# A change to a kernel

A Trainium2 kernel in Tile for eight cores. Each change is traced through the code before it is run; then its result is given, and at the end why.

## The inputs

From the reference program:

~~~python
kernel_name = 'mk_seq_postln_d1_jaxref_r8_f0c93c'
~~~

The reference program's inputs, by name, type and shape, before any split over the cores:

~~~text
L0_attn_x: bfloat16 [8, 512, 256]
L0_attn_Wq: bfloat16 [16, 256, 16]
L0_attn_bq: bfloat16 [16, 16]
L0_attn_Wk: bfloat16 [16, 256, 16]
L0_attn_bk: bfloat16 [16, 16]
L0_attn_Wv: bfloat16 [16, 256, 16]
L0_attn_bv: bfloat16 [16, 16]
L0_attn_Wo: bfloat16 [256, 256]
L0_attn_bo: bfloat16 [256]
L0_ffn_gate_w: bfloat16 [256, 768]
L0_ffn_up_w: bfloat16 [256, 768]
L0_ffn_down_w: bfloat16 [768, 256]
L0_ffn_gate_scale: bfloat16 [768]
L0_ffn_up_scale: bfloat16 [768]
L0_ffn_down_scale: bfloat16 [256]
~~~

## The kernel

This version passes the check below. Lines that stand in the diff are not repeated here, as marked.

~~~python
from concourse import mybir
import concourse.bass as bass
from concourse.masks import make_identity
F32 = mybir.dt.float32
BF = mybir.dt.bfloat16
I32 = mybir.dt.int32
U16 = mybir.dt.uint16
ALU = mybir.AluOpType
ACT = mybir.ActivationFunctionType
# ... lines 10 to 15 stand in the diff
        "L0_attn_x": (ALL, None, None),
        "L0_ffn_gate_w": ("hbm", ("core_a", "core_b")),
        "L0_ffn_up_w": ("hbm", ("core_a", "core_b")),
        "L0_ffn_down_w": (None, ALL),
        "L0_ffn_gate_scale": (("core_a", "core_b"),),
        "L0_ffn_up_scale": (("core_a", "core_b"),),
        "L0_ffn_down_scale": (ALL,),
# ... lines 23 to 44 stand in the diff
        freed_by = {}
        for n, o in ops.items():
# ... lines 47 to 55 stand in the diff
            for d in o["deps"]:
                if d not in end:
                    return None
                t = max(t, end[d] + (self.HOP if o["eng"] != "none" else 0))
            need = {}
            for tag, key in o["acq"]:
                i = len(allocs[tag]) + need.get(tag, 0) - self.caps[tag]
                need[tag] = need.get(tag, 0) + 1
                if i >= 0:
                    if i >= len(allocs[tag]):
                        return None
                    for f in freed_by[allocs[tag][i]]:
                        if f not in end:
                            return None
                        t = max(t, end[f] + self.HOP)
            return t
        todo = list(ops)
        while todo:
            cand = {}
            for n in todo:
                t = earliest(n)
                if t is not None:
                    cand.setdefault(ops[n]["eng"], []).append((t, n))
            assert cand, [n for n in todo][:12]
            eng = min(cand, key=lambda e: min(cand[e])[0])
            t0 = min(cand[eng])[0]
            best = max(
                (c for c in cand[eng] if c[0] <= t0 + 0.1),
                key=lambda c: prio[c[1]] + ops[c[1]]["bias"] - 2.0 * (c[0] - t0)
                + (0.3 if ops[c[1]]["mode"] == mode.get(eng) else 0.0),
# ... lines 86 to 123 stand in the diff
        return ps_s.tile([128, 2, 512], F32, name=name, tag="s")
    def gtile(shape, dt, name):
        return ps_g.tile(shape, dt, name=name, tag="g")
    ident = cp.tile([128, 128], BF, name="ident")
    make_identity(nc, ident[:])
    pidx = cp.tile([128, 1], I32, name="pidx")
    nc.gpsimd.iota(pidx[:], [[0, 1]], base=0, channel_multiplier=1)
    xs = cp.tile([128, 4, 256], BF, name="xs")
    xin = ins["L0_attn_x"][0].rearrange("(b p) c -> p b c", p=128)
    wq, wk, wv = (cp.tile([128, 16, 2, 16], BF, name="w" + n) for n in "qkv")
    win = {n: ins["L0_attn_W" + n].rearrange("h (p j) d -> p h j d", j=2) for n in "qkv"}
    nc.sync.dma_start(out=xs[:, 0, :], in_=xin[:, 0, :])
    nc.scalar.dma_start(out=wq[:], in_=win["q"])
    nc.sync.dma_start(out=wk[:], in_=win["k"])
    nc.scalar.dma_start(out=xs[:, 1:4, :], in_=xin[:, 1:4, :])
    nc.sync.dma_start(out=wv[:], in_=win["v"])
    bqk = cp.tile([128, 2, 2], BF, name="bqk")
    for i, n in enumerate("qk"):
        nc.gpsimd.dma_start(
            out=bqk[:, i, :], in_=ins["L0_attn_b" + n].rearrange("(m h) d -> (h d) m", m=2)
        )
    mine = cp.tile([128, NW], BF, name="mine")
    nc.sync.dma_start(out=mine[:, 0:192], in_=ins["L0_ffn_gate_w"][:, :])
    nc.sync.dma_start(out=mine[:, 192:384], in_=ins["L0_ffn_up_w"][:, :])
    dw = ins["L0_ffn_down_w"].rearrange("(q r) o -> r q o", r=192)
    dm = mine[:, 384:576].rearrange("p (k o) -> p k o", k=6)
    nc.sync.dma_start(out=dm[:, 0:4, :], in_=dw[0:128])
    for e in range(2):
        nc.sync.dma_start(out=dm[64 * e : 64 * e + 64, 4:6, :], in_=dw[128:192, e::2, :])
    scl = cp.tile([128, NW], BF, name="scl")
    for n, lo, rep, w in (("gate", 0, 1, 192), ("up", 192, 1, 192), ("down", 384, 6, 32)):
        s = ins[f"L0_ffn_{n}_scale"]
        nc.sync.dma_start(
            out=scl[:, lo : lo + rep * w].rearrange("p (c i) -> p c i", c=rep),
            in_=s[:].unsqueeze(0).unsqueeze(0).broadcast_to([128, rep, w]),
        )
    bvo = cp.tile([128, 2, 256], BF, name="bvo")
    nc.gpsimd.dma_start(
        out=bvo[:, 0, :],
        in_=ins["L0_attn_bv"].rearrange("h d -> (h d)").unsqueeze(0).broadcast_to([128, 256]),
    )
    nc.gpsimd.dma_start(out=bvo[:, 1, :], in_=ins["L0_attn_bo"][:].unsqueeze(0).broadcast_to([128, 256]))
    wo = cp.tile([128, 2, 256], BF, name="wo")
    nc.sync.dma_start(out=wo[:], in_=ins["L0_attn_Wo"].rearrange("(k p) o -> p k o", p=128))
    junk = cp.tile([128, 256], BF, name="junk")
    nc.vector.memset(junk[:], 1.0)
    nhalf = cp.tile([128, 1], F32, name="nhalf")
    nc.vector.memset(nhalf[:], -0.5)
    vx = cp.tile([128, 4, 16, 17], BF, name="vx")
    nc.vector.memset(vx[:, :, :, 16:17], 1.0)
    pbit = cp.tile([128, 1], I32, name="pbit")
    nc.vector.tensor_single_scalar(pbit[:], pidx[:], 16, ALU.bitwise_and)
# ... lines 176 to 186 stand in the diff
    xT = cp.tile([128, 2, 512], BF, name="xT")
    wqj = cp.tile([128, 2, 16, 16], BF, name="wqj")
    wkj = cp.tile([128, 2, 16, 16], BF, name="wkj")
    qT = cp.tile([128, 2, 512], BF, name="qT")
    kT = cp.tile([128, 2, 2, 512], BF, name="kT")
    kb = cp.tile([128, 2, 2], F32, name="kb")
    xb = cp.tile([128, 4, 256], F32, name="xb")
    def f_kb():
        for e in range(2):
            nc.vector.tensor_scalar(kb[:, e, :], bqk[:, 1, :], hmask[:, e : e + 1], None, ALU.mult)
    add("kb", "DVE", 0.14, ["Lbqk"], f_kb)
    for j in range(2):
        add(f"wqj{j}", "DVE", 0.135, ["Lwq"], lambda j=j: nc.vector.tensor_copy(wqj[:, j], wq[:, :, j, :]))
        add(f"wkj{j}", "DVE", 0.135, ["Lwk"], lambda j=j: nc.vector.tensor_copy(wkj[:, j], wk[:, :, j, :]))
    def f_xt(b):
        tp = T["xt", b] = gtile([128, 2, 128], BF, "tpx")
        for j in range(2):
            nc.tensor.transpose(tp[:, j, :], xs[:, b, j::2], ident[:])
# ... lines 205 to 211 stand in the diff
                    p[:, m, :], lhsT=w[:, j, 8 * m : 8 * m + 8, :], rhs=xT[:, j, b * 128 : b * 128 + 128],
                    start=(j == 0), stop=(j == 1),
# ... lines 214 to 220 stand in the diff
        kp = T["kp", b]
        if e == 1 and b < 2:
            for m in range(2):
                nc.scalar.activation(
                    kT[:, e, m, b * 128 : b * 128 + 128], kp[:, m, :], ACT.Identity,
                    bias=kb[:, e, m : m + 1], scale=hmask[:, e : e + 1],
# ... lines 227 to 233 stand in the diff
        p = T["vp", b] = gtile([128, 256], F32, "vp")
        for j in range(2):
            nc.tensor.matmul(
                p[:], lhsT=xT[:, j, b * 128 : b * 128 + 128], rhs=wv[:, :, j, :],
                start=(j == 0), stop=(j == 1),
            )
    def f_ve(b):
        nc.vector.tensor_tensor(
            vx[:, b, :, 0:16], T["vp", b][:].rearrange("p (h d) -> p h d", d=16),
            bvo[:, 0, :].rearrange("p (h d) -> p h d", d=16), ALU.add,
# ... lines 244 to 263 stand in the diff
    wov = cp.tile([128, NW], BF, name="wov")
    wsc = cp.tile([128, NW], BF, name="wsc")
    wf = cp.tile([128, 8, NW], BF, name="wf")
    wc = cp.tile([128, 2, 2, 2, 128], BF, name="wc")
    magf = mag[:].bitcast(BF)
    add("z0", "DVE", 0.22, ["Lmine"], lambda: nc.vector.tensor_single_scalar(
        mag[:], mine[:].bitcast(U16), 0x7F80, ALU.bitwise_and))
    add("z1", "DVE", 0.22, ["z0"], lambda: nc.vector.tensor_scalar(
        mag[:], mag[:], float(0x3C80), float(0x0A40), ALU.max, ALU.add))
    add("z2", "DVE", 0.66, ["z1"], lambda: nc.vector.tensor_tensor(wr[:], mine[:], magf, ALU.add))
    add("z3", "DVE", 0.66, ["z2"], lambda: nc.vector.tensor_tensor(w8[:], wr[:], magf, ALU.subtract))
    add("z4", "DVE", 0.2, ["z3"], lambda: nc.vector.tensor_scalar(
        wov[:], w8[:], OVF, 1.0 / OVF, ALU.mult, ALU.mult))
    add("z5", "DVE", 0.35, ["z4", "Lscl"], lambda: nc.vector.tensor_tensor(wsc[:], wov[:], scl[:], ALU.mult))
    def gather(dst, src):
        with tc.collective(replica_groups=group, shared_outs=[dst], sems=1) as cc:
            (recv,) = cc.sems
            inc = cc.remote_dma_broadcast_einops(dst, src, remote_sem=recv, repeat="R p f -> S p R f")
            cc.wait_inc(recv, inc, acquire=[dst])
    add("zg", "Pool", 0.4, ["z5"], lambda: gather(wf[:], wsc[:]))
    add("zw", "none", 4.6, ["zg"])
    def f_wc(v):
        for j in range(2):
            lo = 192 * v + 128
            nc.vector.tensor_copy(
                wc[:, v, :, j, :].rearrange("p c (e i) -> p c e i", e=2),
                wf[:, 4 * j : 4 * j + 4, lo : lo + 64].rearrange("p (e c) i -> p c e i", c=2),
            )
    for v in range(2):
        add(f"wc{v}", "DVE", 0.4, ["zw"], lambda v=v: f_wc(v))
    def wgu(v, k, c):
        if k < 4:
            return wf[:, 2 * k + c, 192 * v : 192 * v + 128]
        return wc[:, v, c, k - 4, :]
    rl = cp.tile([128, 4, 16], F32, name="rl")
    pairs = []
    pairs.append((0, [[[0, 1, 8, 9], [2, 3, 10, 11]], [[4, 5, 12, 13], [6, 7, 14, 15]]]))
    for m in range(2):
        pairs.append((1, [[[8 * m + 4 * g, 8 * m + 4 * g + 1], [8 * m + 4 * g + 2, 8 * m + 4 * g + 3]]
                          for g in range(2)]))
    for tb in (2, 3):
        for m in range(2):
            for e in range(2):
                pairs.append((tb, [[[8 * m + 4 * g + e], [8 * m + 4 * g + 2 + e]] for g in range(2)]))
    def hp(tb):
        return 4 >> tb if tb < 2 else 1
# ... lines 310 to 328 stand in the diff
        nc.scalar.activation(p[:], T["s", pi, k], ACT.Exp, scale=0.25)
    def f_m(pi, k):
        tb = pairs[pi][0]
        diag = T["p", pi, k][:, :, :, tb * 128 : tb * 128 + 128]
        nc.gpsimd.affine_select(
            diag, diag, [[0, 2], [0, hp(tb)], [1, 128]], ALU.is_ge, 0.0, base=0, channel_multiplier=-1
        )
    def f_pv(pi, k):
        tb, units = pairs[pi]
        p = T["p", pi, k]
        first = ("o", tb) not in T
        if first:
            T["o", tb] = ps_o.tile([128, 16, 17], F32, name="o", tag="o")
        o = T["o", tb]
        for b in range(2):
            for hi in range(hp(tb)):
                h = units[k][b][hi]
                for sb in range(tb + 1):
                    nc.tensor.matmul(
                        o[:, h, :], lhsT=p[:, b, hi, sb * 128 : sb * 128 + 128],
                        rhs=vx[:, sb, h, :], start=first, stop=(sb == tb), skip_group_check=True,
                    )
                    first = False
    pvs = {tb: [] for tb in range(4)}
    last_exp = None
    for pi, (tb, units) in enumerate(pairs):
        hpb, w = hp(tb), (tb + 1) * 128
        nmm = 4 * hpb * (tb + 1)
# ... lines 357 to 399 stand in the diff
            s = T[src, tb]
            for k in range(2):
# ... lines 402 to 410 stand in the diff
        y = wp.tile([128, 256], BF, name="y")
        nc.vector.tensor_tensor(
            y[:].rearrange("p (h d) -> p h d", d=16), T["o", tb][:, :, 0:16],
# ... lines 414 to 425 stand in the diff
                    nc.tensor.matmul(
                        s[:, v, j * 128 : j * 128 + 128], lhsT=wgu(v, 2 * i + j, c),
# ... lines 428 to 453 stand in the diff
        gather(oa[:], T["ot", tb][:])
    def f_st(tb):
# ... lines 456 to 486 stand in the diff
~~~

## The check

Each version is built for the chip and then run in the instruction-level simulator with its race detector on. The run must end, and the outputs must be finite and agree with the reference within bounds. A version can fail by a data race, a semaphore race, a deadlock, NaN or inf, wrong values, a read of memory that it has not written, or a refusal by the build. The simulator fills memory that was never written with NaN and refuses most reads of bytes that still belong to an earlier tile. Tile gives a tile its slot at its first write; tiles of one tag take their slots in the order in which the code first writes them, while other ready work may be reordered; a deadlock over slots is found when the kernel is built.

## Change 1, to the kernel above

~~~diff
--- before.py
+++ after.py
@@ -10,6 +10,44 @@
 ALL = ("core_a", "core_b", "hbm")
 EPS = 1e-5
 NW = 576
+RES_PE, SILU, ACT_FLIP = (3,), (2, 3), (3,)
+BIAS = {
+    "qe2": -9.3, "d00": -7.9, "d01": -5.4, "d02": 1.4, "s31": 27.1, "d30": 23.7, "d31": 22.4, "d32": 37.2,
+    "h20": 9.7, "h21": 13.8, "h22": 17.3, "sg11": 16.8, "nv2": -7.3, "e41": -3.8, "x11": 11.5, "s50": -24.0,
+    "d21": 17.1, "x1T1": 3.2, "e31": -8.4, "wv2": 3.1, "h30": 2.7, "nb1": 16.7, "wo1": -16.4, "silu": -26.1,
+    "th30": -7.5, "th31": -19.3, "th32": -36.3, "ke20": -12.2, "ke21": 9.4, "v71": -0.6, "wp3": -10.0, "s20": -2.9,
+    "m61": -12.2, "xc1": 31.9, "m90": 20.5, "vp0": 20.9, "d10": 4.8, "d11": -5.4, "d12": -3.4, "s00": 18.9,
+    "s01": 14.1, "e30": -7.0, "v91": 19.9, "e100": -12.6, "m20": 2.9, "m21": -15.3, "qp3": -6.4, "wkj0": -3.6,
+    "v00": 5.2, "wc1": -20.2, "v61": -5.9, "th20": 3.7, "ot3": 1.3, "nv0": 6.6, "qe0": 10.1, "wp2": 11.7,
+    "e61": -6.7, "kp3": -10.3, "v70": -10.2, "y1": 7.6, "h12": 9.4, "v20": 8.0, "v21": -6.7, "ve3": 5.9, "z5": -9.0,
+    "xb2": -8.5, "kp1": 10.7, "wr0": 18.5, "v40": 5.4, "v41": -1.8, "ag1": -6.6, "ty2": 17.7, "wb0": -19.2,
+    "ke31": 3.1, "m71": -29.3, "h11": 1.8, "xt0": 6.7, "e60": -5.2, "e50": 10.8, "e51": 11.9, "wo3": 1.5, "ag2": 3.8,
+    "ve2": -4.2, "nv3": -3.7, "wb2": -8.5, "s21": 9.2, "m30": 18.3, "m31": -5.0, "kb": 3.7, "th00": -1.5,
+    "th01": 17.5, "th02": 6.4, "wr2": -6.5, "wp0": 11.4, "th21": 15.4, "st2": -9.8, "th11": -5.7, "wv1": -16.2,
+    "ty0": -8.5, "gu31": 26.7, "np0": 10.6, "s41": 7.4, "m50": -9.1, "m51": -11.6, "sg12": -12.8, "s30": -9.1,
+    "z4": 7.3, "e81": 16.0, "vp2": -10.9, "m10": 18.4, "m11": 0.1, "m100": 11.0, "m101": -3.7, "wr1": 23.4,
+    "x13": -8.5, "z2": -9.9, "gu30": 28.7, "gu32": 16.6, "ve1": -11.1, "s11": 3.7, "v01": 17.3, "wkj1": 14.4,
+    "m80": -12.5, "m81": -8.6, "e20": 0.8, "wqj1": 0.9, "st3": 1.9, "e90": -13.6, "e70": -0.3, "h31": -3.4,
+    "x1T0": -19.0, "wb1": 2.6, "wo0": 2.2, "m60": -2.7, "e71": 8.4, "rl0": 14.9, "qp1": -16.3, "e10": -21.9,
+    "nr2": 8.9, "m40": -17.3, "ty1": 8.1, "s51": -3.7, "ot0": -15.0, "rl3": 7.0, "s10": -7.0, "s100": -6.8,
+    "s101": -1.4, "xb0": 2.3, "gu10": 5.8, "gu11": 4.2, "gu12": 2.4, "d20": 9.8, "d22": 11.0, "s80": 8.8,
+    "s81": -4.3, "wp1": 4.9, "e80": 14.0, "x10": 19.1, "x12": -7.3, "x1T2": -2.3, "x1T3": 11.5, "s70": 0.2,
+    "s71": 26.1, "s60": -9.3, "s61": 7.3, "e21": 4.5, "z0": -6.6, "y3": 21.8, "st0": 1.8, "e00": -15.2, "nr1": -20.9,
+    "ke10": -9.9, "ag3": 13.9, "e11": -16.9, "v90": -3.2, "y0": 5.1, "yT0": 12.6, "yT1": 18.2, "y2": 2.9, "yT2": 9.2,
+    "yT3": 11.9, "e91": -10.9, "s90": 22.3, "th12": 16.5, "wv3": 6.7, "tx11": -15.9, "rl2": -18.3, "sg01": 2.9,
+    "sg02": 24.8, "xc2": 0.7, "v10": 26.0, "v11": 27.5, "v100": 30.3, "v101": 32.5, "h00": 2.4, "h01": -0.1,
+    "h02": 7.1, "qe3": -3.5, "m00": -4.4, "m01": -5.3, "v51": 5.8, "gu01": 6.2, "e101": 4.3, "sg00": 21.4,
+    "kp0": 3.5, "m41": -4.9, "xc3": -23.3, "sg10": -8.9, "tx10": -1.7, "qp2": -11.5, "ke00": -11.3, "ke01": 4.2,
+    "np2": -3.2, "ve0": 4.2, "ke30": 13.5, "e40": 6.0, "th22": 15.3, "nb2": -1.4, "v30": 3.8, "v31": 8.0,
+    "nb0": -10.4, "xt2": -3.9, "wo2": 37.4, "ot2": -2.3, "gu20": -16.9, "e01": -3.1, "v50": -13.5, "ag0": 5.8,
+    "qp0": 8.8, "rl1": 8.8, "gu00": 0.8, "v81": -16.3, "wqj0": 6.9, "m70": -22.8, "nv1": 7.2, "s40": -1.4,
+    "h32": -0.2, "s91": 2.1, "v80": -6.4, "nb3": 5.2, "ot1": -9.9, "qe1": 5.9, "np3": 17.8, "gu02": 12.8,
+    "th10": 3.1, "vp3": 4.8, "st1": 11.9, "wv0": -0.8, "xc0": 1.8, "tx12": -17.3, "tx13": -16.7, "zg": -3.2,
+    "z1": 12.6, "wb3": -0.8, "m91": 27.4, "vp1": -0.2, "z3": -23.5, "nr0": 6.0, "ke11": -1.2, "xt3": -4.8,
+    "wx3": -2.2, "np1": -12.1, "v60": -12.8, "kp2": -0.3, "gu21": -2.4, "wc0": -11.7, "gu22": -4.0, "xb1": -0.8,
+    "xt1": -0.6, "h10": 6.3,
+}
+PE0, FILL = 9.3, (9.0, 22.0)
 OVF = 1.1 * 2.0**119
 def input_shard_spec():
     return {
@@ -23,22 +61,31 @@
     }
 class Plan:
     HOP = 0.12
+    TICK = 3.413
+    SLOW, FAST, BUSY = 1200.0, 1950.0, 3100.0
     def __init__(self, caps):
         self.caps = caps
         self.ops = {}
-    def add(self, name, eng, dur, deps, fn=None, acq=(), frees=(), mode=None, at=0.0, bias=0.0):
+        self.filler = None
+        self.joined = set()
+    def add(self, name, eng, dur, deps, fn=None, acq=(), frees=(), mode=None, at=0.0, bias=0.0, join=None):
         assert name not in self.ops, name
-        self.ops[name] = dict(eng=eng, dur=dur, deps=list(deps), fn=fn, acq=acq, frees=frees, mode=mode, at=at, bias=bias)
-    def order(self):
+        self.ops[name] = dict(
+            eng=eng, dur=dur, deps=list(deps), fn=fn, acq=list(acq), frees=frees, mode=mode, at=at, bias=bias, join=join
+        )
+    def order(self, t_begin, fill_from, fill_to):
         ops = self.ops
         users = {n: [] for n in ops}
         for n, o in ops.items():
             for d in o["deps"]:
                 users[d].append(n)
         prio = {}
+        def guess(o):
+            d = o["dur"]
+            return d[0] / 1600 + d[2] if isinstance(d, tuple) else d
         def rank(n):
             if n not in prio:
-                prio[n] = ops[n]["dur"] + max([rank(u) + self.HOP for u in users[n]], default=0.0)
+                prio[n] = guess(ops[n]) + max([rank(u) + self.HOP for u in users[n]], default=0.0)
             return prio[n]
         for n in ops:
             rank(n)
@@ -47,9 +94,20 @@
             for key in o["frees"]:
                 freed_by.setdefault(key, []).append(n)
         end, start, seq = {}, {}, []
-        free = {}
+        free = {"PE": t_begin}
         mode = {}
         allocs = {t: [] for t in self.caps}
+        work = {}
+        def pe_run(t, cols, weighted):
+            while cols > 1e-6:
+                k = int(t / self.TICK)
+                f = self.FAST if work.get(k - 1, 0.0) >= self.BUSY else self.SLOW
+                n = min(cols, ((k + 1) * self.TICK - t) * f + 1e-3)
+                work[k] = work.get(k, 0.0) + weighted * n / cols
+                weighted -= weighted * n / cols
+                t += n / f
+                cols -= n
+            return t
         def earliest(n):
             o = ops[n]
             t = max(free.get(o["eng"], 0.0), o["at"])
@@ -86,38 +144,82 @@
             )
             t, n = best
             o = ops[n]
-            dur = o["dur"]
-            if o["mode"] and mode.get(eng) not in (None, o["mode"]):
-                dur += 0.1
-            if o["mode"]:
-                mode[eng] = o["mode"]
+            both = None
+            if o["join"]:
+                both = o["join"]
+                todo.remove(n)
+                end[n] = 0.0
+                for tag, key in o["acq"]:
+                    allocs[tag].append(key)
+                t2 = earliest(both)
+                for tag, key in o["acq"]:
+                    allocs[tag].remove(key)
+                todo.append(n)
+                del end[n]
+                if t2 is None or t2 > t + 0.2:
+                    both = None
+                else:
+                    t = max(t, t2)
+                    self.joined.add(n)
+            if eng == "PE":
+                gap = t - free["PE"] - (0.1 if mode.get("PE") == "q" else 0.0) - 0.06
+                if gap > 0.1 and fill_from <= free["PE"] and t <= fill_to:
+                    t1 = free["PE"]
+                    k = 0
+                    while t1 < t - 0.16:
+                        t1 = pe_run(t1, 128, 128)
+                        k += 1
+                    if k:
+                        seq.append(k)
+                        mode["PE"] = "f"
+                        t = max(t, t1)
+                t1 = t + (0.1 if mode.get("PE") not in (None, o["mode"]) else 0.0)
+                mode["PE"] = o["mode"]
+                cols, weighted, fixed = o["dur"]
+                if both:
+                    weighted *= 2
+                if cols:
+                    t1 = pe_run(t1, cols, weighted) + fixed
+                else:
+                    k = int(t1 / self.TICK)
+                    work[k] = work.get(k, 0.0) + weighted
+                    t1 += fixed
+            else:
+                t1 = t + o["dur"]
             for tag, key in o["acq"]:
                 allocs[tag].append(key)
-            start[n], end[n] = t, t + dur
-            free[eng] = max(free.get(eng, 0.0), t + dur) if eng != "none" else 0.0
+            start[n], end[n] = t, t1
+            if eng != "none":
+                free[eng] = max(free.get(eng, 0.0), t1)
             seq.append(n)
             todo.remove(n)
-        self.start, self.end = start, end
+            if both:
+                for tag, key in ops[both]["acq"]:
+                    allocs[tag].append(key)
+                start[both], end[both] = t, t1
+                todo.remove(both)
+        self.start, self.end, self.work = start, end, work
         return seq
 def kernel(tc, ins, outs):
     nc = tc.nc
     with (
         tc.sbuf_pool(name="const", bufs=1) as cp,
-        tc.sbuf_pool(name="work", bufs=2) as wp,
+        tc.sbuf_pool(name="work", bufs=4) as wp,
         tc.sbuf_pool(name="probs", bufs=8) as pp,
-        tc.psum_pool(name="ps_s", bufs=2) as ps_s,
+        tc.psum_pool(name="ps_s", bufs=3) as ps_s,
         tc.psum_pool(name="ps_o", bufs=1) as ps_o,
-        tc.psum_pool(name="ps_g", bufs=3) as ps_g,
+        tc.psum_pool(name="ps_g", bufs=1) as ps_g,
         tc.manual_schedule(),
     ):
         plan = body(tc, nc, ins, outs[0], cp, wp, pp, ps_s, ps_o, ps_g)
-        for name in plan.order():
-            fn = plan.ops[name]["fn"]
-            if fn:
-                fn()
+        for name in plan.order(PE0, FILL[0], FILL[1]):
+            if isinstance(name, int):
+                plan.filler(name)
+            elif plan.ops[name]["fn"]:
+                plan.ops[name]["fn"]()
 def body(tc, nc, ins, out, cp, wp, pp, ps_s, ps_o, ps_g):
     group = [list(range(8))]
-    plan = Plan({"s": 2, "g": 3, "o": 1, "p": 8})
+    plan = Plan({"s": 3, "g": 1, "o": 1, "p": 8})
     add = plan.add
     T = {}
     def slot(name):
@@ -176,11 +278,11 @@
     hmask = cp.tile([128, 2], F32, name="hmask")
     nc.vector.tensor_scalar(hmask[:, 0:1], pbit[:], -1.0 / 16, 1.0, ALU.mult, ALU.add)
     nc.vector.tensor_scalar(hmask[:, 1:2], pbit[:], 1.0 / 16, None, ALU.mult)
-    def warm(n):
-        w = ps_o.tile([128, 256], F32, name="warm", tag="o")
+    def filler(n):
+        w = ps_o.tile([128, 128], F32, name="warm", tag="o")
         for _ in range(n):
-            nc.tensor.matmul(w[:], lhsT=junk[:, 0:128], rhs=junk[:], start=True, stop=True)
-    warm(8)
+            nc.tensor.matmul(w[:], lhsT=junk[:, 0:128], rhs=junk[:, 0:128], start=True, stop=True)
+    plan.filler = filler
     for n, t in (("x0", 11.0), ("wq", 11.9), ("wk", 12.8), ("bqk", 12.6), ("x1", 13.4), ("wv", 14.3),
                  ("mine", 15.4), ("scl", 17.0), ("bvo", 15.5), ("wo", 17.6)):
         add("L" + n, "none", 0.0, [], at=t)
@@ -205,7 +307,9 @@
     def f_xc(b):
         (nc.scalar.copy if b % 2 else nc.vector.tensor_copy)(xT[:, :, b * 128 : b * 128 + 128], T["xt", b][:])
     def f_qp(b, w, name):
-        p = T[name, b] = gtile([128, 2, 128], F32, name)
+        if name == "qp":
+            T["pr", b] = slot("pr")
+        p = T[name, b] = T["pr", b][:, int(name == "kp"), 0:256].rearrange("p (m t) -> p m t", m=2)
         for m in range(2):
             for j in range(2):
                 nc.tensor.matmul(
@@ -214,7 +318,7 @@
                 )
     def f_qe(b):
         nc.vector.tensor_tensor(
-            qT[:, :, b * 128 : b * 128 + 128], T["qp", b][:],
+            qT[:, :, b * 128 : b * 128 + 128], T["qp", b],
             bqk[:, 0, :].unsqueeze(2).broadcast_to([128, 2, 128]), ALU.add,
         )
     def f_ke(b, e):
@@ -227,7 +331,7 @@
                 )
         else:
             nc.vector.scalar_tensor_tensor(
-                kT[:, e, :, b * 128 : b * 128 + 128], kp[:], hmask[:, e : e + 1],
+                kT[:, e, :, b * 128 : b * 128 + 128], kp, hmask[:, e : e + 1],
                 kb[:, e, :].unsqueeze(2).broadcast_to([128, 2, 128]), ALU.mult, ALU.add,
             )
     def f_vp(b):
@@ -244,20 +348,20 @@
         )
     for b in range(4):
         lx = "Lx0" if b == 0 else "Lx1"
-        add(f"xt{b}", "PE", 0.22, [lx], lambda b=b: f_xt(b), acq=[("g", f"xt{b}")], mode="f")
+        add(f"xt{b}", "PE", (256, 256, 0.03), [lx], lambda b=b: f_xt(b), acq=[("g", f"xt{b}")], mode="f")
         add(f"xc{b}", "ACT" if b % 2 else "DVE", 0.26 if b % 2 else 0.2, [f"xt{b}"], lambda b=b: f_xc(b), frees=[f"xt{b}"])
-        add(f"qp{b}", "PE", 0.43, [f"xc{b}", "wqj0", "wqj1"], lambda b=b: f_qp(b, wqj, "qp"),
-            acq=[("g", f"qp{b}")], mode="f")
-        add(f"qe{b}", "DVE", 0.335, [f"qp{b}", "Lbqk"], lambda b=b: f_qe(b), frees=[f"qp{b}"])
-        add(f"kp{b}", "PE", 0.43, [f"xc{b}", "wkj0", "wkj1"], lambda b=b: f_qp(b, wkj, "kp"),
-            acq=[("g", f"kp{b}")], mode="f")
+        add(f"qp{b}", "PE", (512, 512, 0.03), [f"xc{b}", "wqj0", "wqj1"], lambda b=b: f_qp(b, wqj, "qp"),
+            acq=[("s", f"qk{b}")], mode="f")
+        add(f"qe{b}", "DVE", 0.335, [f"qp{b}", "Lbqk"], lambda b=b: f_qe(b), frees=[f"qk{b}"])
+        add(f"kp{b}", "PE", (512, 512, 0.03), [f"xc{b}", f"qp{b}", "wkj0", "wkj1"], lambda b=b: f_qp(b, wkj, "kp"), mode="f")
         for e in range(2):
-            add(f"ke{b}{e}", "ACT" if e and b < 2 else "DVE", 0.4, [f"kp{b}", "kb"],
-                lambda b=b, e=e: f_ke(b, e), frees=[f"kp{b}"])
-        add(f"vp{b}", "PE", 0.43, [f"xc{b}", "Lwv"], lambda b=b: f_vp(b), acq=[("g", f"vp{b}")], mode="f")
+            add(f"ke{b}{e}", "ACT" if e and b < 2 else "DVE", 0.4, [f"kp{b}", "kb"] + ([f"ke{b}0"] if e else []),
+                lambda b=b, e=e: f_ke(b, e), frees=[f"qk{b}"])
+        add(f"vp{b}", "PE", (512, 512, 0.03), [f"xc{b}", "Lwv"], lambda b=b: f_vp(b), acq=[("g", f"vp{b}")], mode="f")
         add(f"ve{b}", "DVE", 0.335, [f"vp{b}", "Lbvo"], lambda b=b: f_ve(b), frees=[f"vp{b}"])
-        add(f"xb{b}", "Pool", 0.55, [lx, "Lbvo"], lambda b=b: nc.gpsimd.tensor_tensor(
-            xb[:, b, :], xs[:, b, :], bvo[:, 1, :], ALU.add))
+        if b not in RES_PE:
+            add(f"xb{b}", "Pool", 0.55, [lx, "Lbvo"], lambda b=b: nc.gpsimd.tensor_tensor(
+                xb[:, b, :], xs[:, b, :], bvo[:, 1, :], ALU.add))
     mag = cp.tile([128, NW], U16, name="mag")
     wr = cp.tile([128, NW], F32, name="wr")
     w8 = cp.tile([128, NW], BF, name="w8")
@@ -310,19 +414,21 @@
     def f_s(pi, k):
         tb, units = pairs[pi]
         hpb, w = hp(tb), (tb + 1) * 128
-        view = slot("s")[:, :, 0 : hpb * w].rearrange("p b (h w) -> p b h w", h=hpb)
-        T["s", pi, k] = view
+        ks = [k, 1] if (k == 0 and f"s{pi}0" in plan.joined) else [k]
+        for k in ks:
+            T["s", pi, k] = slot("s")[:, :, 0 : hpb * w].rearrange("p b (h w) -> p b h w", h=hpb)
         for hi in range(hpb):
             for sb in range(tb + 1):
-                for b in range(2):
-                    h = units[k][b][hi]
-                    m, g, e = h // 8, (h % 8) // 2, h % 2
-                    nc.tensor.matmul(
-                        view[:, b, hi, sb * 128 : sb * 128 + 128],
-                        lhsT=kT[32 * g : 32 * g + 32, e, m, sb * 128 : sb * 128 + 128],
-                        rhs=qT[32 * g : 32 * g + 32, m, tb * 128 : tb * 128 + 128],
-                        start=True, stop=True,
-                    )
+                for k in ks:
+                    for b in range(2):
+                        h = units[k][b][hi]
+                        m, g, e = h // 8, (h % 8) // 2, h % 2
+                        nc.tensor.matmul(
+                            T["s", pi, k][:, b, hi, sb * 128 : sb * 128 + 128],
+                            lhsT=kT[32 * g : 32 * g + 32, e, m, sb * 128 : sb * 128 + 128],
+                            rhs=qT[32 * g : 32 * g + 32, m, tb * 128 : tb * 128 + 128],
+                            start=True, stop=True,
+                        )
     def f_e(pi, k):
         tb = pairs[pi][0]
         p = T["p", pi, k] = pp.tile([128, 2, hp(tb), (tb + 1) * 128], BF, name="p", tag="p")
@@ -357,43 +463,47 @@
         deps = [f"qe{tb}"] + [f"ke{b}{e}" for b in range(tb + 1) for e in range(2)]
         for k in range(2):
             prev = [f"s{pi}0"] if k else [f"s{pi - 1}1"] if pi else []
-            add(f"s{pi}{k}", "PE", nmm * 0.1 / 4 + 0.05, deps + prev, lambda pi=pi, k=k: f_s(pi, k),
-                acq=[("s", f"s{pi}{k}")], mode="q", bias=8.0)
+            add(f"s{pi}{k}", "PE", (nmm * 32, nmm * 16, 0.04), deps + prev, lambda pi=pi, k=k: f_s(pi, k),
+                acq=[("s", f"s{pi}{k}")], mode="q", join=None if k else f"s{pi}1")
             add(f"e{pi}{k}", "ACT", 0.05 + 2 * hpb * w / 1200, [f"s{pi}{k}"] + ([last_exp] if last_exp else []),
-                lambda pi=pi, k=k: f_e(pi, k), acq=[("p", f"p{pi}{k}")], frees=[f"s{pi}{k}"], bias=8.0)
+                lambda pi=pi, k=k: f_e(pi, k), acq=[("p", f"p{pi}{k}")], frees=[f"s{pi}{k}"])
             last_exp = f"e{pi}{k}"
             add(f"m{pi}{k}", "Pool", 0.1 + 2 * hpb * 128 / 1100, [f"e{pi}{k}"], lambda pi=pi, k=k: f_m(pi, k))
             first = not pvs[tb]
-            add(f"v{pi}{k}", "PE", 0.027 * 2 * hpb * (tb + 1), [f"m{pi}{k}"] + [f"ve{b}" for b in range(tb + 1)]
+            add(f"v{pi}{k}", "PE", (0, 34 * hpb * (tb + 1), 0.027 * 2 * hpb * (tb + 1)), [f"m{pi}{k}"] + [f"ve{b}" for b in range(tb + 1)]
                 + (pvs[tb][-1:] or (pvs[tb - 1][-1:] if tb else [])), lambda pi=pi, k=k: f_pv(pi, k),
                 acq=[("o", f"o{tb}")] if first else (), frees=[f"p{pi}{k}"], mode="f")
             pvs[tb].append(f"v{pi}{k}")
     def norm(n, tb, src, freed, dst, res, deps):
         key = (n, tb)
         def f_r():
-            r = wp.tile([128, 256], F32, name="r", bufs=3)
+            r = wp.tile([128, 256], F32, name="r", bufs=8)
             nc.vector.tensor_tensor(r[:], T[src, tb], res(), ALU.add)
             T[key, "r"] = r[:]
         def f_bs():
-            bs = T[key, "bs"] = wp.tile([128, 6], F32, name="bs", bufs=4)
+            if tb in RES_PE:
+                T[key, "r"] = T[src, tb]
+            bs = T[key, "bs"] = wp.tile([128, 6], F32, name="bs", bufs=8)
             nc.vector.bn_stats(bs[:], T[key, "r"])
         def f_mv():
-            mv = T[key, "mv"] = wp.tile([128, 2], F32, name="mv", bufs=4)
+            mv = T[key, "mv"] = wp.tile([128, 2], F32, name="mv", bufs=8)
             nc.vector.bn_aggr(mv[:], T[key, "bs"][:])
             nc.vector.tensor_single_scalar(mv[:, 1:2], mv[:, 1:2], EPS, ALU.add)
         def f_rs():
-            rs = T[key, "rs"] = wp.tile([128, 1], F32, name="rs", bufs=4)
+            rs = T[key, "rs"] = wp.tile([128, 1], F32, name="rs", bufs=8)
             nc.gpsimd.tensor_tensor(rs[:], T[key, "mv"][:, 1:2], nhalf[:], ALU.pow)
         def f_n():
-            t = T[dst, tb] = wp.tile([128, 256], BF, name=dst, bufs=3)
+            t = T[dst, tb] = wp.tile([128, 256], BF, name=dst, bufs=4)
             nc.vector.tensor_scalar(
                 t[:], T[key, "r"], T[key, "mv"][:, 0:1], T[key, "rs"][:], ALU.subtract, ALU.mult
             )
-        add(f"{n}r{tb}", "DVE", 0.335, deps, f_r, frees=[freed])
-        add(f"{n}b{tb}", "DVE", 0.335, [f"{n}r{tb}"], f_bs)
+        if tb not in RES_PE:
+            add(f"{n}r{tb}", "DVE", 0.335, deps, f_r, frees=[freed])
+            deps, freed = [f"{n}r{tb}"], None
+        add(f"{n}b{tb}", "DVE", 0.335, deps, f_bs)
         add(f"{n}v{tb}", "DVE", 0.27, [f"{n}b{tb}"], f_mv)
         add(f"{n}p{tb}", "Pool", 0.6, [f"{n}v{tb}"], f_rs)
-        add(f"{dst}{tb}", "DVE", 0.323, [f"{n}p{tb}"], f_n)
+        add(f"{dst}{tb}", "DVE", 0.323, [f"{n}p{tb}"], f_n, frees=[freed] if freed else ())
     def flip(src, dst, tb, dep):
         def f_t():
             tp = T["tp" + src, tb] = gtile([128, 2, 128], BF, "tp")
@@ -402,9 +512,9 @@
                 nc.tensor.transpose(tp[:, k, :], s[:, k * 128 : k * 128 + 128], ident[:])
         def f_c():
             t = T[dst, tb] = wp.tile([128, 2, 128], BF, name=dst)
-            nc.vector.tensor_copy(t[:], T["tp" + src, tb][:])
-        add(f"t{src}{tb}", "PE", 0.22, [dep], f_t, acq=[("g", f"t{src}{tb}")], mode="f")
-        add(f"{dst}{tb}", "DVE", 0.2, [f"t{src}{tb}"], f_c, frees=[f"t{src}{tb}"])
+            (nc.scalar.copy if tb in ACT_FLIP else nc.vector.tensor_copy)(t[:], T["tp" + src, tb][:])
+        add(f"t{src}{tb}", "PE", (256, 256, 0.03), [dep], f_t, acq=[("g", f"t{src}{tb}")], mode="f")
+        add(f"{dst}{tb}", "ACT" if tb in ACT_FLIP else "DVE", 0.25 if tb in ACT_FLIP else 0.2, [f"t{src}{tb}"], f_c, frees=[f"t{src}{tb}"])
     def f_rl(tb):
         nc.vector.reciprocal(rl[:, tb, :], T["o", tb][:, :, 16])
     def f_y(tb):
@@ -414,12 +524,23 @@
             rl[:, tb, :].unsqueeze(2).broadcast_to([128, 16, 16]), ALU.mult,
         )
         T["y", tb] = y
+    def f_wx(tb):
+        r = T["rp", tb] = slot("rp")[:, 0, 0:256]
+        nc.tensor.matmul(r, lhsT=ident[:], rhs=xs[:, tb, :], start=True, stop=False, skip_group_check=True)
+        nc.tensor.matmul(
+            r, lhsT=junk[0:1, 0:128], rhs=bvo[0:1, 1, :], start=False, stop=False, skip_group_check=True
+        )
     def f_wo(tb):
-        r = T["rp", tb] = gtile([128, 256], F32, "rp")[:]
+        pre = tb in RES_PE
+        if not pre:
+            T["rp", tb] = gtile([128, 256], F32, "rp")[:]
         for k in range(2):
-            nc.tensor.matmul(r, lhsT=T["yT", tb][:, k, :], rhs=wo[:, k, :], start=(k == 0), stop=(k == 1))
+            nc.tensor.matmul(
+                T["rp", tb], lhsT=T["yT", tb][:, k, :], rhs=wo[:, k, :], start=(k == 0 and not pre), stop=(k == 1),
+                skip_group_check=True,
+            )
     def f_gu(tb, i):
-        s = T["gu", tb, i] = gtile([128, 2, 256], F32, "gu")
+        s = T["gu", tb, i] = slot("gu")[:, :, 0:256]
         for v in range(2):
             for j in range(2):
                 for c in range(2):
@@ -428,26 +549,39 @@
                         rhs=T["x1T", tb][:, c, :], start=(c == 0), stop=(c == 1),
                     )
     def f_th(tb, i):
-        th = T["th", tb, i] = wp.tile([128, 256], F32, name="th", bufs=3)
-        nc.scalar.activation(th[:], T["gu", tb, i][:, 0, :], ACT.Tanh, scale=0.5)
+        th = T["th", tb, i] = wp.tile([128, 256], F32, name="th", bufs=12)
+        if tb in SILU:
+            nc.scalar.activation(th[:], T["gu", tb, i][:, 0, :], ACT.Silu)
+        else:
+            nc.scalar.activation(th[:], T["gu", tb, i][:, 0, :], ACT.Tanh, scale=0.5)
     def f_sg(tb, i):
-        sg = T["sg", tb, i] = wp.tile([128, 256], F32, name="sg")
+        sg = T["sg", tb, i] = wp.tile([128, 256], F32, name="sg", bufs=12)
         nc.vector.scalar_tensor_tensor(
             sg[:], T["th", tb, i][:], 1.0, T["gu", tb, i][:, 0, :], ALU.add, ALU.mult
         )
     def f_h(tb, i):
-        h = T["h", tb, i] = wp.tile([128, 256], BF, name="h", bufs=6)
+        h = T["h", tb, i] = wp.tile([128, 256], BF, name="h", bufs=12)
+        if tb in SILU:
+            nc.vector.tensor_tensor(h[:], T["th", tb, i][:], T["gu", tb, i][:, 1, :], ALU.mult)
+            return
         nc.vector.scalar_tensor_tensor(
             h[:], T["sg", tb, i][:], 0.5, T["gu", tb, i][:, 1, :], ALU.mult, ALU.mult
         )
     def f_d(tb, i):
         if i == 0:
-            T["r2", tb] = slot("r2")[:, 0, 0:256] if tb == 3 else gtile([128, 256], F32, "r2")[:]
+            if tb in RES_PE:
+                T["r2", tb] = slot("r2")[:, 0, 0:256]
+                nc.tensor.matmul(
+                    T["r2", tb], lhsT=ident[:], rhs=T["x1", tb][:], start=True, stop=False, skip_group_check=True
+                )
+            else:
+                T["r2", tb] = gtile([128, 256], F32, "r2")[:]
         for j in range(2):
             k = 2 * i + j
             nc.tensor.matmul(
                 T["r2", tb], lhsT=T["h", tb, i][:, j * 128 : j * 128 + 128],
-                rhs=wf[:, :, 384 + 32 * k : 384 + 32 * k + 32], start=(k == 0), stop=(k == 5),
+                rhs=wf[:, :, 384 + 32 * k : 384 + 32 * k + 32], start=(k == 0 and tb not in RES_PE),
+                stop=(k == 5), skip_group_check=True,
             )
     def f_out(tb):
         oa = T["oa", tb] = wp.tile([128, 8, 256], BF, name="oa")
@@ -456,31 +590,40 @@
         nc.sync.dma_start(
             out=out[:, tb * 128 : tb * 128 + 128, :].rearrange("r p c -> p r c"), in_=T["oa", tb][:]
         )
+    tanhs = []
+    def f_silu():
+        t = wp.tile([128, 1], F32, name="dummy")
+        nc.scalar.activation(t[:], nhalf[:], ACT.Silu)
     for tb in range(4):
         add(f"rl{tb}", "DVE", 0.165, pvs[tb][-1:], lambda tb=tb: f_rl(tb))
         add(f"y{tb}", "DVE", 0.335, [f"rl{tb}"], lambda tb=tb: f_y(tb), frees=[f"o{tb}"])
         flip("y", "yT", tb, f"y{tb}")
-        add(f"wo{tb}", "PE", 0.43, [f"yT{tb}", "Lwo"], lambda tb=tb: f_wo(tb), acq=[("g", f"rp{tb}")], mode="f")
-        norm("n", tb, "rp", f"rp{tb}", "x1", lambda tb=tb: xb[:, tb, :], [f"wo{tb}", f"xb{tb}"])
+        pre = tb in RES_PE
+        if pre:
+            add(f"wx{tb}", "PE", (512, 258, 0.03), [f"v{len(pairs) - 2}0", "e101"], lambda tb=tb: f_wx(tb), acq=[("s", f"rp{tb}")], mode="f")
+        add(f"wo{tb}", "PE", (512, 512, 0.03), [f"yT{tb}", "Lwo"] + ([f"wx{tb}"] if pre else []), lambda tb=tb: f_wo(tb),
+            acq=[] if pre else [("g", f"rp{tb}")], mode="f")
+        norm("n", tb, "rp", f"rp{tb}", "x1", lambda tb=tb: xb[:, tb, :], [f"wo{tb}"] + ([] if pre else [f"xb{tb}"]))
         flip("x1", "x1T", tb, f"x1{tb}")
         for i in range(3):
             hk = f"{tb}{i}"
-            add(f"gu{hk}", "PE", 0.86, [f"x1T{tb}", "zw"] + (["wc0", "wc1"] if i == 2 else []),
-                lambda tb=tb, i=i: f_gu(tb, i), acq=[("g", f"gu{hk}")], mode="f")
-            add(f"th{hk}", "ACT", 0.264, [f"gu{hk}"], lambda tb=tb, i=i: f_th(tb, i))
-            add(f"sg{hk}", "DVE", 0.335, [f"th{hk}"], lambda tb=tb, i=i: f_sg(tb, i))
-            add(f"h{hk}", "DVE", 0.335, [f"sg{hk}"], lambda tb=tb, i=i: f_h(tb, i), frees=[f"gu{hk}"])
-            add(f"d{hk}", "PE", 0.43, ([f"h{tb}{j}" for j in range(3)] if tb < 3 else [f"h{hk}"]) + ([f"d{tb}{i - 1}"] if i else []),
-                lambda tb=tb, i=i: f_d(tb, i), acq=() if i else [("s" if tb == 3 else "g", f"r2{tb}")], mode="f")
+            add(f"gu{hk}", "PE", (1024, 1024, 0.03), [f"x1T{tb}", "zw"] + (["wc0", "wc1"] if i == 2 else []),
+                lambda tb=tb, i=i: f_gu(tb, i), acq=[("s", f"gu{hk}")], mode="f")
+            silu = tb in SILU
+            add(f"th{hk}", "ACT", 0.264, [f"gu{hk}"] + (["silu"] if silu else []), lambda tb=tb, i=i: f_th(tb, i))
+            if not silu:
+                add(f"sg{hk}", "DVE", 0.335, [f"th{hk}"], lambda tb=tb, i=i: f_sg(tb, i))
+                tanhs.append(f"th{hk}")
+            add(f"h{hk}", "DVE", 0.335, [f"th{hk}" if silu else f"sg{hk}"], lambda tb=tb, i=i: f_h(tb, i), frees=[f"gu{hk}"])
+            add(f"d{hk}", "PE", (512, 512, 0.03), ([f"h{tb}{j}" for j in range(3)] if tb not in RES_PE else [f"h{hk}"]) + ([f"d{tb}{i - 1}"] if i else []),
+                lambda tb=tb, i=i: f_d(tb, i), acq=() if i else [("s" if tb in RES_PE else "g", f"r2{tb}")], mode="f")
+        if tb == min(SILU):
+            add("silu", "ACT", 1.4, ["e101"] + tanhs, f_silu)
         norm("w", tb, "r2", f"r2{tb}", "ot", lambda tb=tb: T["x1", tb][:], [f"d{tb}2"])
         add(f"ag{tb}", "Pool", 0.2, [f"ot{tb}"], lambda tb=tb: f_out(tb))
         add(f"aw{tb}", "none", 2.8, [f"ag{tb}"])
         add(f"st{tb}", "SP", 0.4, [f"aw{tb}"], lambda tb=tb: f_st(tb))
         add(f"sw{tb}", "none", 3.3, [f"st{tb}"])
-    for tb in range(4):
-        for n in ("rl", "y", "ty", "yT", "wo", "nr", "nb", "nv", "np", "x1", "tx1", "x1T", "wr", "wb", "wv", "wp", "ot", "ag"):
-            plan.ops[f"{n}{tb}"]["bias"] = 3.0 * (3 - tb)
-        for n in ("gu", "th", "sg", "h", "d"):
-            for i in range(3):
-                plan.ops[f"{n}{tb}{i}"]["bias"] = 3.0 * (3 - tb)
+    for name, bias in BIAS.items():
+        plan.ops[name]["bias"] = bias
     return plan
~~~

### Trace

1. The diff in order.
- `RES_PE`, `SILU`, `ACT_FLIP`, `BIAS`, `PE0, FILL = 9.3, (9.0, 22.0)`: constants.
- `Plan`: PE clock model, `join` of two score ops, integers in `seq` for filler.
- Pools: `ps_s` 2 to 3, `ps_g` 3 to 1, `ps_o` stays 1, `work` default 2 to 4.
- `warm(8)` removed; `filler(n)` writes a tile of tag "o".
- `f_qp`, `f_qe`, `f_ke`: q and k share one "s" slot. `f_s`: interleaves two units.
- `norm`, `f_wx`, `f_wo`, `f_d`: residual on the PE for block 3; `flip`: the copy by `nc.scalar.copy` for block 3.
- `f_gu` moves to "s"; `f_th`, `f_h` use Silu for blocks 2 and 3.

2. PSUM space. `ps_s` tiles are 128 x 2 x 512 fp32, 4 KiB, two banks: 3 x 2 = 6. `ps_o` holds 16 x 17 x 4 = 1088 B, one bank. `ps_g` takes one. The sum is 8 of 8 banks, so it fits. In SBUF the largest growth is `oa` from 8 to 16 KiB and `th`, `sg` to 12 KiB each; the sum is not near 208 KiB.

3. Names in `BIAS`. `plan.ops[name]` raises on an absent name. Block 3 no longer has `nr3`, `wr3` or `xb3`; does the table name them? It has `nr0` to `nr2`, `wr0` to `wr2`, `xb0` to `xb2`. `sg` occurs for 0 and 1 only, and `wx3` and `silu` exist. There are 1 + 2 + 8 = 11 pairs, so `s101`, `e101`, `v101` exist. No key error.

4. q and k in one slot. `qp` writes index 0 of the pair (bank 0), `kp` index 1 (bank 1), each 256 fp32. `kp` now depends on `qp`, which creates `T["pr", b]`. The key `qk{b}` is freed by `qe`, `ke0` and `ke1`, all its readers. `ke1` depends on `ke0`, so Scalar and Vector reads of the bank are apart in the plan, and Tile orders them as well.

5. Joined scores. For pair 0, `units` give heads 0,1,8,9 (g = 0), 2,3,10,11 (g = 1), then g = 2 and g = 3. Do two row tiles write one bank, which the Trainium skill's PSUM page warns of? Each (k, b) has its own bank and a single g there, in the pairs of blocks 1 to 3 too. The second op is removed from `todo` and never enters `seq`; `f_s` with k = 0 makes both tiles, slots in order. It closes.

6. Residual in PSUM. `wx3` does `start=True` with the identity over 256 columns, then a K = 1 matmul of ones by `bvo[0:1, 1, :]`, then `wo3` with `start=False`. The PSUM page says a matmul without the first flag adds where the bit is set, and nothing else writes that bank in between. `rp3` is freed by `x13`, after `nb3` and the final read. `r2` of block 3 is alike, freed by `ot3`. Operands are legal, `junk` and `bvo` are written early.

7. Silu. `f_silu` writes a [128, 1] tile from `nhalf`, all 128 partitions written. Silu(x) times up equals the previous 0.5 (tanh + 1) x up. `h` has 12 slots for 12 tiles. Closed.

8. Filler. The lines:
`w = ps_o.tile([128, 128], F32, name="warm", tag="o")`
and `seq.append(k)` when `gap > 0.1 and fill_from <= free["PE"] and t <= fill_to`. The "o" tag has one slot. Other owners are `T["o", tb]`, first written by the first `v` op of a block and last read by `y{tb}`. Does the plan keep filler out of that interval? The filler branch adds no key to `allocs["o"]` and tests none; it tests only time. So the question is whether a PE gap before 22.0 falls after the first `v` op.

9. Timeline. `xt0` is ready at 11.0 + 0.12; the first filler, from 9.3, is harmless since no `o` tile exists. `wqj` ends near 12.3, `qp0` near 12.9, `wkj` near 13.5, `kp0` near 14.1, `ke00` 14.6, `ke01` 15.1. `s00` follows near 15.2 if slots are free, ending 15.5. `e00` lasts 0.05 + 1024/1200 = 0.90: 15.6 to 16.5. `m00` lasts 0.1 + 1024/1100 = 1.03: about 16.7 to 17.7, perhaps half a microsecond later behind `xb`. `ve0` waits for `Lbvo` at 15.5 and one Vector turn. So `v00` runs near 18. Slot contention by `qk1` to `qk3` could push this by one or two microseconds, still under 22.

10. After `v00`. `o0` stays owned until `y0`. `v01` needs `m01`, about 1.03 behind `m00`: near 18.9. Then `rl0` 0.165 and `y0` 0.335 with hops put its end near 19.9. `o1` starts at `v10`, near 20, and must last through `v21`, behind `e11`, `e20`, `e21` at about 1.0 each, so past 22. The "o" slot is thus owned for nearly all of 18 to 22.

11. Is the PE idle there? Its work at 1950 columns per microsecond is 0.29 per `qp`, `kp`, `vp`, 0.16 per `xt`, 0.30 per score op of blocks 0 and 1. All four blocks make about 4.1. Vector must meanwhile do 1.3 to 1.7 per block plus `z0` to `z5`, 2.4 in all, and one `g` slot makes each `xt` and `vp` wait for its copy. Scores wait for `e` ops of 0.9 each. The PE is not the busy engine, so gaps of over 0.16 between 18 and 22 are to be expected, and each puts an integer into `seq`.

12. Effect of one such integer between `v00` and `v01`. Under `tc.manual_schedule()` the code emits filler matmuls before `v01`. Their tile takes its slot at its first write and needs `o0` released. The release needs `v01`, `rl0`, `y0`. `v01` stands behind the filler in the TensorE queue, whose matmuls the TensorE page says stay in program order. That is a cycle over the single slot.

13. Weighing. Steps 2 to 7 close. The riskiest access is the filler's write into tag "o", which no printed line keeps away from a live `o` tile; only a plan with no PE gap between the first `v` op and 22.0 would avoid it, and the hand timeline makes that unlikely though it cannot be exact. The forecast is a slot deadlock found when the kernel is built.

Verdict before the run: it deadlocks (chance of passing: 33 in 100).

### Result

The version passed the check.

## Why change 1 passed

A near version deadlocked:

~~~text
concourse.bass_interp.DeadlockException: Deadlock detected!
Tile sg_828 (needed by I-829, InstTensorScalarPtr from kernel.py::559) is waiting for a slot of tag 'sg' (without tag= or offset=, a tile's tag is its name) of pool 'work' (bufs=2); all of that tag's slots are held by sg_803, sg_815.
Tile gu_852 (needed by I-853, InstMatmult from kernel.py::547) is waiting for a slot of tag 's' of pool 'ps_s' (bufs=3); all of that tag's slots are held by gu_761, gu_778, gu_789.
If the tiles on a line above must be live at the same time, raise bufs= for their tag or give some of them another tag.
[cut]
~~~

From that version to this one (the hunks that bear on the fault; 2 others are left out):

~~~diff
--- before.py
+++ after.py
@@ -205,5 +205,5 @@
     with (
         tc.sbuf_pool(name="const", bufs=1) as cp,
-        tc.sbuf_pool(name="work", bufs=2) as wp,
+        tc.sbuf_pool(name="work", bufs=4) as wp,
         tc.sbuf_pool(name="probs", bufs=8) as pp,
         tc.psum_pool(name="ps_s", bufs=3) as ps_s,
@@ -550,5 +550,5 @@
                     )
     def f_th(tb, i):
-        th = T["th", tb, i] = wp.tile([128, 256], F32, name="th", bufs=3)
+        th = T["th", tb, i] = wp.tile([128, 256], F32, name="th", bufs=12)
         if tb in SILU:
             nc.scalar.activation(th[:], T["gu", tb, i][:, 0, :], ACT.Silu)
@@ -556,10 +556,10 @@
             nc.scalar.activation(th[:], T["gu", tb, i][:, 0, :], ACT.Tanh, scale=0.5)
     def f_sg(tb, i):
-        sg = T["sg", tb, i] = wp.tile([128, 256], F32, name="sg")
+        sg = T["sg", tb, i] = wp.tile([128, 256], F32, name="sg", bufs=12)
         nc.vector.scalar_tensor_tensor(
             sg[:], T["th", tb, i][:], 1.0, T["gu", tb, i][:, 0, :], ALU.add, ALU.mult
         )
     def f_h(tb, i):
-        h = T["h", tb, i] = wp.tile([128, 256], BF, name="h", bufs=6)
+        h = T["h", tb, i] = wp.tile([128, 256], BF, name="h", bufs=12)
         if tb in SILU:
             nc.vector.tensor_tensor(h[:], T["th", tb, i][:], T["gu", tb, i][:, 1, :], ALU.mult)
~~~

The plan must emit an order that every slot pool can honour, yet `Plan({"s": 3, "g": 1, "o": 1, "p": 8})` models only four tags. Tags of `work` are outside it, while `BIAS` may now put `sg02` (24.8) ahead of `h00` (2.4) and `h01` (-0.1) when they are ready together.

The near run shows the danger. `sg_828` waits for a slot that `sg_803` and `sg_815` hold; `sg` there took the pool default, `bufs=2`. Such a slot is freed by the `h` op that reads it, likely placed behind the third `sg` on Vector. The same `h` also frees the `gu` tile, so `gu_852` waits behind `gu_761`, `gu_778`, `gu_789`.

Here `sg` has 6 tiles (blocks 0 and 1, three each) in 12 slots, `th` 12 in 12, `h` 12 in 12. `y`, `yT`, `x1T` and `oa` have 4 tiles in the default 4. None of these tags reuses a slot, so no order of the plan can block on them. That rule comes from the code and the message.

The filler shares the one-slot tag "o" and the plan does not check it. The pass implies that no filler stood between a block's first and last `v` op; no line forbids one.

On a chip. No chip run of this version is shown, and a pass in the simulator leaves that open.

The trace in hindsight. Steps 11 and 13 went wrong. Step 11 says gaps "are to be expected, and each puts an integer into `seq`". It was never run: `order` is plain Python with printed durations, start times and `BIAS`, and its loop decides whether a gap passes `gap > 0.1` before 22.0 with an `o` tile live. Step 11 set PE work against Vector work in total, but left the `v` ops and the score ops out of its 4.1 and fixed the rate at 1950, although `pe_run` uses `SLOW` unless the previous tick reached `BUSY`. Step 12's cycle is sound if such an integer exists; step 13 turned that condition into a forecast. Step 13's "only a plan with no PE gap between the first `v` op and 22.0 would avoid it" is too strong: a filler between `y0` and `v10` finds the slot free, and one after a block's last `v` op need not close a cycle, since `y` needs no later `v`. Two Vector figures of step 11 are also off: block 1 needs 1.07, and `z0` to `z5` sum to 2.31.

Of the slot counts of `work`, step 7 checked that of `h` alone. Step 2 counted bytes only. Comparing the `caps` keys with the `wp.tile` names, then tiles with `bufs`, would have shown the exposed tags and that the new `bufs` counts close them.

The hazard of step 8 does stand in the passing version, unguarded by any line, but its plan did not meet it.

To carry over. When a change replaces the priorities of a hand-built order, list the tags the planner does not model and compare tiles with slots for each. For a modelled tag used outside the model, run the planner's loop before calling a collision likely.
